# A change to a kernel

A Trainium2 kernel in raw Bass. Each change is traced through the code before it is run; then its result is given, and at the end why.

## The inputs

From the reference program:

~~~python
kernel_name = 'mk_gps_d2_gnn_r8_21a7ee'
~~~

The reference program's inputs, by name, type and shape:

~~~text
x: float32 [1250, 512]
src: int32 [20000]
dst: int32 [20000]
edge_attr_8: float32 [20000, 8]
L0_gnn_ln_g: float32 [512]
L0_gnn_ln_b: float32 [512]
L0_gnn_Wq: float32 [512, 512]
L0_gnn_bq: float32 [512]
L0_gnn_Wk: float32 [512, 512]
L0_gnn_bk: float32 [512]
L0_gnn_Wv: float32 [512, 512]
L0_gnn_bv: float32 [512]
L0_gnn_W1: float32 [512, 512]
L0_gnn_b1: float32 [512]
L0_gnn_W2: float32 [512, 512]
L0_gnn_b2: float32 [512]
L0_mix_Wqkv: float32 [1536, 512]
L0_mix_Wout: float32 [512, 512]
L0_mix_bout: float32 [512]
L0_ffn_Wg: float32 [512, 8]
L0_ffn_bg: float32 [8]
L0_ffn_W1: float32 [8, 512, 256]
L0_ffn_b1: float32 [8, 256]
L0_ffn_W2: float32 [8, 256, 512]
L0_ffn_b2: float32 [8, 512]
L1_gnn_W1l: float32 [512, 512]
L1_gnn_b1l: float32 [512]
L1_gnn_W1r: float32 [512, 512]
L1_gnn_W2l: float32 [512, 512]
L1_gnn_b2l: float32 [512]
L1_gnn_W2r: float32 [512, 512]
L1_gnn_ln1_w: float32 [512]
L1_gnn_ln1_b: float32 [512]
L1_gnn_ln2_w: float32 [512]
L1_gnn_ln2_b: float32 [512]
L1_mix_Wq: float32 [512, 512]
L1_mix_Wk: float32 [512, 512]
L1_mix_Wv: float32 [512, 512]
L1_mix_Wo: float32 [512, 512]
L1_mix_bo: float32 [512]
L1_mix_proj: float32 [266, 64]
L1_ffn_Wg: float32 [512, 16]
L1_ffn_bg: float32 [16]
L1_ffn_We: float32 [16, 512, 512]
L1_ffn_be: float32 [16, 512]
~~~

## The kernel

This version passes the check below. Parts that the changes do not touch are left out, as marked.

~~~python
from collections import namedtuple
from contextlib import ExitStack
import concourse.bass as bass
from concourse import mybir
import numpy as np
P = 128
N = 1250
D = 512
E = 20000
H = 8
HD = D // H
NT = 10
NP = NT * P
LAST = N - (NT - 1) * P
KC = D // P
GRP = [(0, 4), (4, 4), (8, 2)]
CH = [(0, 512), (512, 512), (1024, 256)]
EP = 125
ET = E // EP
ST = 176
TILES = 166
# ... lines 22 to 33 stand in the diff
F32 = mybir.dt.float32
F32R = mybir.dt.float32r
BF16 = mybir.dt.bfloat16
F16 = mybir.dt.float16
I32 = mybir.dt.int32
# ... lines 39 to 42 left out
def constants():
# ... lines 44 to 57 left out
    c[:, 648:650] = (i[:, None] // HD) == np.arange(2)[None, :]
    c[:, 656:784] = (i[:, None] // HD) == (i[None, :] // HD)
    c[:, 784:792] = np.arange(8)
    c[:8, 792 + 128:792 + 136] = np.eye(8)
    c[:, 1056:1056 + BITS] = 2.0 ** np.arange(BITS)
    return c, np.broadcast_to(np.arange(NP, dtype=np.float16), (P, NP)).copy()
class Build:
# ... lines 65 to 70 stand in the diff
        nc = self.nc
        self.stage = n = self.stage + 1
        def sb(name, shape, dt=F32):
            self.where[name] = -(-nc.sbuf_base // 32) * 32
            return ctx.enter_context(nc.sbuf_tensor(f"s{n}_{name}", shape, dt))
        ps = lambda name, shape, dt=F32: ctx.enter_context(nc.psum_tensor(f"s{n}_{name}", shape, dt))
        self.held = held = []
        ctx.callback(self.clear, held)
        s = namedtuple("Semaphores", sems)(*[self.semaphore(f"{n}_{self.stage}") for n in sems.split()])
        return sb, ps, s
    def clear(self, held):
        if held:
            self.nc.clear_and_free_semaphores(held)
            self.nc.all_engine_barrier()
# ... lines 85 to 90 stand in the diff
        n[0] += 1
        ins.then_inc(sem, 1)
        eng.wait_ge(sem, n[0])
# ... lines 94 to 116 left out
def product(nc, dst, lhs, rhs, first=True, last=True):
# ... lines 118 to 120 left out
def product3(nc, dst, lh, ll, rh, rl):
    return product(nc, dst, lh + ll + lh, rh + rh + rl)
def tile(x, t):
    return [x[:, c, t * P:(t + 1) * P] for c in range(x.shape[1])]
def chunks(w, c0=0, cw=D):
    return [w[:, c, c0:c0 + cw] for c in range(w.shape[1])]
def transposes(nc, fill, rows, ident, t0, nt, c):
    dst = fill.take()
    for t in range(nt):
        last = nc.tensor.transpose(dst[:, t * P:(t + 1) * P], rows[:, t0 + t, c * P:(c + 1) * P], ident)
# ... lines 131 to 176 left out
        return self.nc.scalar.activation(out, rows, ACT.Identity, scale=self.ln[:, n % 4, 2:3], bias=self.ln[:, n % 4, 3:4])
def row_chunks(w):
    return w.rearrange("(c p) n -> p c n", p=P)
def bcast(v, parts=P):
    return v.rearrange("(a n) -> a n", a=1).broadcast_to([parts, v.shape[0]])
def prepare(b, top):
    nc, a = b.nc, b.a
    psb, _, _ = b.tools(top, "")
    b.cst = psb("cst", [P, 1056 + BITS])
# ... lines 186 to 188 left out
    b.cols = psb("cols", [P, 28])
    b.deg = psb("deg", [P, NT])
    b.few = psb("few", [1, 1], I32)
    b.R0 = psb("R0", [P, NT, D])
    b.xnT = psb("xnT", [P, KC, NP])
    b.rs = psb("rs", [P, NT])
# ... lines 195 to 215 stand in the diff
        oh = sb("oh", [P, ET, HI + LO], BF16)
        xn_reg = sb("xn_rows", [P, NT * D])
# ... lines 218 to 223 stand in the diff
        hist = hist_reg[:HI, :].rearrange("p (l t) -> p l t", l=LO)
        lnb = b.over("hist", "lnb", [P, KC, P])
        cum_reg = sb("cum", [P, LO * ET])
# ... lines 227 to 232 left out
        identb = sb("identb", [P, P], BF16)
        before = sb("before", [EP, EP], BF16)
        picks = [sb(f"pick{i}", [EP, 3, WB]) for i in range(2)]
        hilo = b.over("pick0", "hilo", [EP, 2, ET], I32)
# ... lines 237 to 239 left out
        pos = sb("pos", [EP, 3, 12], I32)
        bank = [ps(f"bank{i}", [P, D]) for i in range(8)]
# ... lines 242 to 245 left out
        HISTS, TURNS = ET // 32, ET // 8
        THREES = [(t, min(3, ET - t)) for t in range(0, ET, 3)]
# ... lines 248 to 250 left out
        block = ctx.enter_context(nc.Block())
        @block.sync
        def _(sp):
            sp.dma_start(ids_i[:, 0, :], a["src"].rearrange("(p t) -> p t", p=EP)).then_inc(s.ids_in, 16)
# ... lines 255 to 274 stand in the diff
                    sp.wait_ge(s.kv_sb, n + 1)
                    sp.dma_start(PROJ[i][2][j * P:(j + 1) * P, :], kvs[:, n % 4, :]).then_inc(kv_out[n % 4], 16)
# ... lines 277 to 280 left out
        def _(pool):
            nc.gpsimd.memset(pad[:, :, :], 0.0).then_inc(s.zero_in, 1)
            pool.wait_ge(s.zero_in, 1)
            nc.gpsimd.memset(ohT[64:HI + LO, :, EP:WB], 0.0).then_inc(s.zero_in, 1)
            pool.wait_ge(s.zero_in, 2)
            for j in (0, 3):
                last = nc.gpsimd.memset(pad[:, :, j:j + 1], -1.0)
# ... lines 288 to 293 stand in the diff
                    pool.wait_ge(s.ids, t // 12 + 1)
                nc.gpsimd.indirect_dma_start(
                    out=b.rec_dram, out_offset=bass.IndirectOffsetOnAxis(ap=rowid[:, t:t + 1], axis=0),
                    in_=rec[:, t, :], in_offset=None).then_inc(b.scattered, 16)
        @block.scalar
        def _(act):
            n = [0]
            def take():
                n[0] += 1
                act.wait_ge(s.tp, n[0])
                return bank[(n[0] - 1) % 4]
            for k in range(HISTS):
                src = take()
                nc.scalar.activation(hist[:, :, 32 * k:32 * k + 32], src[:HI, :].rearrange("p (t l) -> p l t", t=32),
                                     ACT.Copy).then_inc(s.tp_free, 1)
            act.wait_ge(s.stats, 1)
            nc.scalar.activation(ln[:, 0, :], ln[:, 0, :], ACT.Sqrt).then_inc(s.roots, 1)
            for g in range(TURNS):
                src = take()
                nc.scalar.activation(ohT[:, 8 * g:8 * g + 8, 0:EP],
                                     src[:, :].bitcast(BF16)[:HI + LO, :].rearrange("p (t e) -> p t e", t=8)[:, :, 0:EP],
                                     ACT.Copy).then_inc(s.tp_free, 1)
# ... lines 316 to 330 left out
        def _(dve):
# ... lines 332 to 356 left out
            dve.wait_ge(s.tp_free, HISTS)
# ... lines 358 to 372 left out
            link(v.scalar_tensor_tensor(out=off[:, 2:3], in0=totals[:HI, 258:259], scalar=float(P), in1=off[:, 1:2],
                                        op0=ALU.mult, op1=ALU.add))
            v.tensor_copy(b.starts[0:1, 0:10], totals[0:1, 264:274])
            link(v.scalar_tensor_tensor(out=cum, in0=cum, scalar=off[:, 2:3], in1=hist, op0=ALU.add, op1=ALU.subtract))
            dve.wait_ge(s.zero_in, 2)
# ... lines 378 to 388 stand in the diff
                t0 = 12 * g
                nt = sum(k for _, k in GROUPS[g])
                for t, k in GROUPS[g]:
                    src = bank[4 + n[0] % 4][:EP, 0:k * WB].rearrange("p (t e) -> p t e", t=k)
# ... lines 393 to 397 left out
                    v.tensor_tensor(pick[:, 0:k, EP:WB].rearrange("p t (i l) -> p t i l", i=2),
                                    src[:, :, EP:WB].rearrange("p t (i l) -> p t i l", i=2),
                                    oh[:EP, t:t + k, HI:].unsqueeze(2).broadcast_to([EP, k, 2, LO]), ALU.mult).then_inc(s.mm_free, 1)
                    dve.wait_ge(s.mm_free, n[0])
                    last = v.tensor_reduce(place_f[:, t - t0:t - t0 + k], pick[:, 0:k, :], AX.X, ALU.add)
                link(last)
# ... lines 404 to 410 stand in the diff
                n[0] += 1
                dve.wait_ge(s.mm, n[0])
                if t < 0:
                    dve.wait_ge(w_in[i], 32)
# ... lines 415 to 420 left out
                v.scalar_tensor_tensor(out=kvs[:, j % 4, :], in0=src[:, :], scalar=b.rs[:, t:t + 1],
                                       in1=bias[:, i, :], op0=ALU.mult, op1=ALU.add).then_inc(s.kv_sb, 1)
                dve.wait_ge(s.kv_sb, j + 1)
# ... lines 424 to 429 left out
            place(1)
            dve.wait_ge(s.gb_in, 16)
# ... lines 432 to 438 stand in the diff
                place(g)
                for i, t in fills_after(g):
                    project(i, t)
        @block.tensor
        def _(pe):
# ... lines 444 to 454 left out
            for k in range(HISTS):
                dst = take()
                for i in range(32):
                    t = 32 * k + i
                    if t % (ET // 4) == 0:
                        pe.wait_ge(s.onehot, 1 + t // (ET // 4))
# ... lines 461 to 488 left out
            for t0, nt in GRP:
                pe.wait_ge(s.xn, t0 + nt)
                for c in range(KC):
# ... lines 492 to 494 left out
                    last.then_inc(s.tp, 1)
            for g in range(2, len(GROUPS)):
                places(g)
                if g == 2:
                    pe.wait_ge(s.lnb, 1)
                    pe.wait_ge(s.tp_free, n[0])
                for i, t in fills_after(g):
                    if t < 0:
                        pe.wait_ge(w_in[i], 32)
                    dst = fill()
                    for c in range(KC):
                        last = nc.tensor.matmul(dst[:, :], lnb[:, c, :] if t < 0 else xgT[:, c, t * P:(t + 1) * P], w[i][:, c, :],
                                                start=(c == 0), stop=(c == KC - 1))
                    last.then_inc(s.mm, 1)
def linear_attention(b, top):
    nc, a, cst = b.nc, b.a, b.cst
# ... lines 511 to 522 stand in the diff
        qT = sb("qT", [P, KC, NP])
        nmax = sb("nmax", [P, KC])
# ... lines 525 to 534 stand in the diff
        degm = sb("degm", [P, 2])
        WORDS = TILES // BITS + 1
        begin = sb("begin", [1, NT - 1])
        step = b.over("q", "step", [1, WORDS * BITS, NT - 1])
        steps = sb("steps_f", [1, WORDS * BITS + WORDS])
        deg_dram = nc.dram_tensor("deg_dram", (3, NP), F32).ap()
        THREES = [(t, min(3, ET - t)) for t in range(0, ET, 3)]
        bank = [ps(f"bank{i}", [P, D]) for i in range(8)]
# ... lines 543 to 550 stand in the diff
                             ).then_inc(s.deg_out, 16)
            sp.wait_ge(s.deg_out, 48)
            with nc.allow_non_contiguous_dma("node degrees, one word each"):
# ... lines 554 to 561 stand in the diff
            for t in range(SORTED_EARLY, ET):
                nc.gpsimd.indirect_dma_start(
                    out=b.rec_dram, out_offset=bass.IndirectOffsetOnAxis(ap=b.rowid[:, t:t + 1], axis=0),
                    in_=b.rec[:, t, :], in_offset=None).then_inc(b.scattered, 16)
            pool.wait_ge(b.scattered, 16 * ET)
        @block.tensor
        def _(pe):
            na, nd = [0], [0]
            def fill_a():
                n = na[0]
                na[0] += 1
                if n >= 4:
                    pe.wait_ge(s.fa_free, n - 3)
                return bank[n % 4]
            def fill_d():
                n = nd[0]
                nd[0] += 1
                if n == 3:
                    pe.wait_ge(s.dst_sb, 1)
                if n >= 4:
# ... lines 582 to 608 stand in the diff
                    dst = fill_a()
                    for t in range(nt):
                        last = nc.tensor.transpose(dst[:, t * P:(t + 1) * P], kT[:, m, (t0 + t) * P:(t0 + t + 1) * P], ident)
                    last.then_inc(s.fa, 1)
            for t0, nt in GRP:
                pe.wait_ge(s.qn, t0 + nt)
                for m in range(KC):
# ... lines 616 to 618 left out
                    last.then_inc(s.fa, 1)
            pe.wait_ge(s.v_in, NT)
            pe.wait_ge(s.krow, 3 * KC)
# ... lines 622 to 628 left out
            for m in range(KC):
                pe.wait_ge(s.ctx_in, m + 1)
                for c0, cw in CH:
                    dst = fill_a()
                    nc.tensor.matmul(dst[:, 0:cw], cx[:, m, :], qT[:, m, c0:c0 + cw], start=True, stop=True).then_inc(s.fa, 1)
            pe.wait_ge(s.degmax, 1)
            nc.tensor.transpose(bank[7][0:1, 0:P], degm[:, 0:1], ident).then_inc(s.dst_ps, 1)
        @block.scalar
        def _(act):
            n = [0]
            def empty(out, shape, sem):
                act.wait_ge(s.fa, n[0] + 1)
                src = bank[n[0] % 4][:, 0:shape]
                if len(out.shape) == 3:
                    src = src.rearrange("p (t d) -> p t d", d=out.shape[2])
# ... lines 644 to 652 stand in the diff
                                     accum_out=ksum[:, m:m + 1]).then_inc(s.kexp, 1)
            for t in range(NT):
                act.wait_ge(s.qsub, t + 1)
                nc.scalar.activation(q[:, t, :], q[:, t, :], ACT.Exp).then_inc(s.qexp, 1)
                empty(v[:, t, :], D, None)
            act.wait_ge(s.fa_free, n[0])
# ... lines 659 to 662 left out
            act.wait_ge(s.fa_free, n[0])
            act.sem_inc(s.krow, 3 * KC)
# ... lines 665 to 667 left out
            act.wait_ge(s.fa_free, n[0])
            act.sem_inc(s.qT_in, 3 * KC)
            for m in range(KC):
                for c0, cw in CH:
                    empty(b.xnT[:, m, c0:c0 + cw], cw, None)
            act.wait_ge(s.fa_free, n[0])
        @block.vector
        def _(dve):
# ... lines 676 to 681 stand in the diff
            link(nc.vector.tensor_reduce(steps[:, 0:WORDS * BITS], step[:, :, :], AX.X, ALU.add))
            by_word = steps[:, 0:WORDS * BITS].rearrange("p (w i) -> p w i", w=WORDS)
# ... lines 684 to 696 stand in the diff
            each = lambda x: x.unsqueeze(2).broadcast_to([P, H, HD])
            def normalise(t):
                dve.wait_ge(s.qexp, t + 1)
# ... lines 700 to 707 stand in the diff
                nc.vector.tensor_tensor(heads(q[:, t, :]), heads(bank[4 + t % 4][:, :]), each(hm[:, t, 0, :]),
                                        ALU.subtract).then_inc(s.qsub, 1)
# ... lines 710 to 716 left out
            for m in range(KC):
                dve.wait_ge(s.fd, NT + m + 1)
                nc.vector.scalar_tensor_tensor(out=cx[:, m, :], in0=bank[4 + (NT + m) % 4][:, 0:P], scalar=rsum[:, m:m + 1],
                                               in1=cst[:, 656:784], op0=ALU.mult, op1=ALU.mult).then_inc(s.ctx_in, 1)
            dve.wait_ge(s.deg_in, 48)
            link(nc.vector.tensor_tensor(b.deg[:, :], deg3[:, 0, :], deg3[:, 1, :], ALU.add))
            link(nc.vector.tensor_tensor(b.deg[:, :], b.deg[:, :], deg3[:, 2, :], ALU.add))
            nc.vector.tensor_reduce(degm[:, 0:1], b.deg[:, :], AX.X, ALU.max).then_inc(s.degmax, 1)
            dve.wait_ge(s.dst_ps, 2)
# ... lines 726 to 731 stand in the diff
    for t in range(TILES):
        if t:
# ... lines 734 to 736 left out
def edge_scores(b, top):
    nc, a = b.nc, b.a
    psb, _, _ = b.tools(top, "")
    b.AT = psb("AT", [P, NT, NP], F32R)
    b.AT_dram = nc.dram_tensor("AT_dram", (P, NT, NP), F32).ap()
    b.vals = psb("vals", [P, NT, D])
    b.den = psb("den", [P, NT, 3 * H])
    b.fold = top.enter_context(ExitStack())
    psb, _, _ = b.tools(b.fold, "")
    b.last_stored = b.semaphore("last_stored")
    b.w12 = psb("w12", [P, KC, D])
# ... lines 748 to 762 stand in the diff
        away = [sb(f"away{i}", [P, 4 * P], BF16) for i in range(2)]
        ohT = [sb(f"ohT_{i}", [P, 4 * P]) for i in range(2)]
        prod = [sb(f"prod{i}", [P, D]) for i in range(4)]
        kbuf = [sb(f"kbuf{i}", [P, D]) if i % 2 else b.over("vals", f"kbuf{i}", [P, D], F32, i // 2 * D) for i in range(KB)]
        v_out = [b.semaphore(f"v_out{i}") for i in range(2)]
        wv = b.over("AT", "wv", [P, KC, D], F32, KC * NP)
# ... lines 769 to 773 left out
        psD = [ps(f"psD{i}", [P, D]) for i in range(2)]
        psQ = [ps(f"psQ{i}", [P, D]) for i in range(4)]
        recs, W, cst = b.recs, b.W, b.cst
        quad = lambda v: range(4 * v, min(4 * v + 4, TILES))
# ... lines 778 to 786 stand in the diff
            for j in range(NT):
                sp.wait_ge(s.v_sb, j + 1)
                sp.dma_start(b.v_dram[j * P:(j + 1) * P, :], vrow[:, j % 2, :]).then_inc(v_out[j % 2], 16)
            sp.wait_ge(s.vs, NT + 1)
            sp.dma_start(b.w1T[:, :, :], row_chunks(a["L0_gnn_W1T"])).then_inc(b.w12_in, 16)
            sp.dma_start(b.w2[:, :, :], row_chunks(a["L0_gnn_W2"])).then_inc(b.w12_in, 16)
            for i in range(2):
# ... lines 794 to 803 stand in the diff
                                             in_offset=bass.IndirectOffsetOnAxis(ap=recs[:, t, 2:3].bitcast(I32), axis=0)
                                             ).then_inc(arrived[t % KB], 16)
        @block.scalar
        def _(act):
            def one_hots(v):
                w = P * len(quad(v))
                act.wait_ge(s.dist, v + 1)
                nc.scalar.activation(away[v % 2][:, 0:w], psD[v % 2][:, 0:w], ACT.Square, bias=cst[:, 603:604], scale=-1.0).then_inc(s.away, 1)
                if v >= 2:
                    act.wait_ge(s.qe, 4 * v - 4)
                act.wait_ge(s.away, v + 1)
                nc.scalar.activation(ohT[v % 2][:, 0:w], away[v % 2][:, 0:w], ACT.Relu, bias=cst[:, 129:130], scale=-1.0).then_inc(s.ohT, 1)
            act.wait_ge(s.ids, 1)
            nc.scalar.activation(idsT[:, :], psD[1][0:QUADS, :], ACT.Copy).then_inc(s.idsT, 1)
# ... lines 818 to 820 left out
        def _(dve):
            nc.vector.tensor_copy(b.identb[:, :], cst[:, 0:128]).then_inc(s.identb, 1)
# ... lines 823 to 827 left out
            def values(k):
# ... lines 829 to 837 left out
                nc.vector.scalar_tensor_tensor(out=vrow[:, j % 2, :], in0=psV[k % 2][:, :], scalar=b.rs[:, j:j + 1],
                                               in1=bv[:, :], op0=ALU.mult, op1=ALU.add).then_inc(s.v_sb, 1)
                dve.wait_ge(s.v_sb, j + 1)
                nc.vector.engine_nop().then_inc(s.vs_free, 1)
            for t in range(TILES):
# ... lines 843 to 845 left out
                dve.wait_ge(s.qe, t + 1)
                dve.wait_ge(arrived[t % KB], 16 * (t // KB + 1))
                if t >= 4:
                    dve.wait_ge(s.red, t - 3)
                nc.vector.tensor_tensor(prod[t % 4][:, :], psQ[t % 4][:, :], kbuf[t % KB][:, :], ALU.mult).then_inc(s.prod, 1)
# ... lines 851 to 853 left out
            dve.wait_ge(s.red, TILES)
        @block.tensor
        def _(pe):
# ... lines 857 to 864 stand in the diff
            def distances(v):
                if v >= 2:
                    pe.wait_ge(s.away, v - 1)
                nc.tensor.matmul(psD[v % 2][:, :], b.identb[0:QUADS, v:v + 1].broadcast_to([QUADS, P]), idsT[:, :],
                                 start=True, stop=True).then_inc(s.dist, 1)
            pe.wait_ge(s.idsT, 1)
            distances(0)
            for v in range(QUADS):
                if v + 1 < QUADS:
                    distances(v + 1)
                pe.wait_ge(s.ohT, v + 1)
                for i in quad(v):
                    t, g = next(group)
                    if t >= 4:
                        pe.wait_ge(s.prod, t - 3)
                    lhs = ohT[v % 2][:, (t % 4) * P:(t % 4 + 1) * P]
                    nc.tensor.matmul(psQ[t % 4][:, :], lhs, q_rows[:, bass.ds(g, 1), :].rearrange("p t d -> p (t d)"), start=True,
                                     stop=True).then_inc(s.qe, 1)
# ... lines 883 to 892 left out
def edge_softmax(b, top):
    nc, cst = b.nc, b.cst
# ... lines 895 to 897 left out
    psb, _, _ = b.tools(b.ring, "")
    b.vbuf = [psb(f"vbuf{i}", [P, D]) for i in range(VB)]
    b.v_arrived = [b.semaphore(f"v_in{i}") for i in range(VB)]
    with ExitStack() as ctx:
        sb, ps, s = b.tools(ctx, "c srep_s tpw tps evac ends sel selc carried squared minus back spread tb fin less fw fw_free row1")
# ... lines 903 to 907 left out
        T = sb("T", [P, G, P])
# ... lines 909 to 918 left out
        bank = [ps(f"sb{i}", [P, D]) for i in range(8)]
        W, recs = b.W, b.recs
# ... lines 921 to 930 left out
        def _(dve):
# ... lines 932 to 978 left out
            def subtract(n):
# ... lines 980 to 1068 left out
def edge_sums(b, top):
    nc = b.nc
    with ExitStack() as ctx:
        sb, ps, s = b.tools(ctx, "zeroed made0 made1 oh0 oh1 used ready kept counts rounded stored split cv wo_in w12h woh")
        vbuf, arrived, VB = b.vbuf, b.v_arrived, len(b.vbuf)
        made, oh_s = (s.made0, s.made1), (s.oh0, s.oh1)
        zeros = sb("zeros", [P, D])
# ... lines 1076 to 1093 left out
        recs, W = b.recs, b.W
# ... lines 1095 to 1178 left out
        def _(act):
# ... lines 1180 to 1189 left out
            for j in range(NT):
# ... lines 1191 to 1208 left out
                c0 = 0 if j < NT - 1 else D
# ... lines 1210 to 1223 left out
def attention_out(b, top):
    nc, a, cst = b.nc, b.a, b.cst
    ident = cst[:, 0:128]
    b.route = top.enter_context(ExitStack())
    psb, _, _ = b.tools(b.route, "")
    b.wall = psb("wall", [P, EXP0, 4 * D])
    b.rows = b.over("den", "rows", [P, BLOCKS], I32, 128)
# ... lines 1231 to 1234 left out
    with ExitStack() as ctx:
        sb, ps, s = b.tools(ctx, "fa fa_free fd fd_free fv fv_half fv_free lg lg_free pf pf_free b_in listed routed g_in normed biased stats sd scaled xf cv cp "
# ... lines 1237 to 1243 left out
        b.wl = b.over("w12", "wl", [P, KC, D])
# ... lines 1245 to 1259 left out
        b.pos, b.best = b.over("den", "pos", [P, NT, 2], I32), b.over("den", "best", [P, NT, 2], F32, 24)
# ... lines 1261 to 1271 left out
        bank = [ps(f"bank{i}", [P, D]) for i in range(8)]
        _, _, z = b.tools(ctx, "xt xts hid hb gel ht hts sec ysb wl_in")
# ... lines 1274 to 1276 left out
        over = lambda name, shape, words: b.over("xnT", name, shape, F32, words)
# ... lines 1278 to 1286 left out
        vals, R0, mixT = b.vals, b.R0, b.xnT
# ... lines 1288 to 1555 left out
        def _(pe):
            fv = Filler(pe, bank[0:2], s.fv, s.fv_free)
            fa = Filler(pe, bank[2:3], s.fa, s.fa_free)
# ... lines 1559 to 1579 left out
            for t in range(NT + 2):
# ... lines 1581 to 1586 left out
                if t < NT:
                    dst = fd.take()
                    pe.wait_ge(s.mixl, t + 1)
                    xh, xl = chunks(mixh, 0, P), tile(mixl, t)
                    product(nc, dst[:, :], xh + xl + xh, chunks(woh) * 2 + chunks(wol), last=False).then_inc(s.wo_used, 1)
                    pe.wait_ge(s.fv_free, t + 1)
                    xh, xl = chunks(vTh[t % 2], 0, P), chunks(vTl[t % 2], 0, P)
# ... lines 1594 to 1662 left out
def sage(b, top):
    nc, a, cst = b.nc, b.a, b.cst
    ident = cst[:, 0:128]
    with ExitStack() as ctx:
        sb, ps, s = b.tools(ctx, "fa fa_free fy fy_half fy_free fd fd_free stats sd scaled xn z_in hn hw hb h1 cv  "
                                "mid at_in w_in b_in lnv_in x3a wv_in wk_in whi wll wrl xf xlo x_out xh xl wvh wvl wkh wkl fv fv_free b2_in c24 cbt cbs b_hi b_st bb bbs acc")
        sb("w_reg", [P, 5 * D])
        wl, wr = b.wl, b.wr
# ... lines 1671 to 1683 left out
        bank = [ps(f"bank{i}", [P, D]) for i in range(8)]
        R0, xn, xnT, AT = b.R0, b.vals, b.xnT, b.AT
        GB = 4
        g_in = [b.semaphore(f"g_in{i}") for i in range(GB)]
# ... lines 1688 to 1694 left out
        T = [P, KC, NP]
        xh, xl = b.xh, b.xl = b.over("h", "xh", T, F32R), b.over("xnT", "xl", T, F32R)
# ... lines 1697 to 1699 left out
        wk = b.over("AT", "wk", [P, KC, D], F32, 2 * KC * NP)
# ... lines 1701 to 1742 left out
        def _(pe):
            fa = Filler(pe, bank[:2], s.fa, s.fa_free)
# ... lines 1745 to 1815 left out
        def _(act):
            fa = Emptier(act, bank[:2], s.fa, s.fa_free)
# ... lines 1818 to 1846 left out
            for layer, rows in ((0, h), (1, xn)):
# ... lines 1848 to 1854 left out
                for t in range(NT + 1):
# ... lines 1856 to 1870 left out
                    if layer and 4 <= t < 4 + len(CH):
                        act.wait_ge(xT_in[t - 4], 16)
                        c0, cw = CH[t - 4]
# ... lines 1874 to 1884 left out
        def _(dve):
# ... lines 1886 to 1932 left out
            for layer, out in ((0, h), (1, xn)):
# ... lines 1934 to 1940 left out
                for t in range(NT + 3):
# ... lines 1942 to 1949 left out
                    if layer and 5 <= t < 5 + len(CH):
                        c0, cw = CH[t - 5]
# ... lines 1952 to 2007 left out
def performer(b, top):
    nc, a, cst = b.nc, b.a, b.cst
# ... lines 2010 to 2013 left out
    with ExitStack() as ctx:
        sb, ps, s = b.tools(ctx, "w_in whs wls wos p_in p_zero ones_in bo biased cv "
# ... lines 2016 to 2019 left out
        T = [P, KC, NP]
# ... lines 2021 to 2028 left out
        xh, xl, v32 = b.xh, b.xl, b.v32
        assert b.where["xh_reg"] == b.where_xh and b.where["v_reg"] == b.where_v32
        qp = [b.over("vals", f"qp{i}", [P, 3, D], F32, i * 3 * D) for i in range(2)]
        cx = b.over("v_reg", "cx", [P, 36, HD])
# ... lines 2033 to 2047 left out
        we_in = [b.semaphore(f"we_in{c}") for c in range(KC)]
# ... lines 2049 to 2063 left out
        fh, fl = b.over("AT", "fh", T, F32R, KC * NP), b.over("xnT", "fl", T, F32R)
        wes, weh, wel = b.over("AT", "wes", [P, KC, D], F32, 2 * KC * NP), b.over("E0", "weh", [P, KC, D], F32R), b.over("ks", "wel", [P, KC, D], F32R)
# ... lines 2066 to 2071 stand in the diff
        twin = [banks[:, 2 * i:2 * i + 2, 0:M] for i in range(3)]
        R0 = b.R0
        valid = lambda t: P if t < NT - 1 else LAST
        GH = [(t0, nt, h) for t0, nt in GRP for h in range(H)]
        block = ctx.enter_context(nc.Block())
        @block.sync
        def _(sp):
            W = ("L1_mix_Wq", "L1_mix_Wo")
# ... lines 2080 to 2083 left out
            sp.dma_start(wg[:, :, :], row_chunks(a["L1_ffn_Wg"])).then_inc(s.g_in, 16)
            sp.dma_start(bg[:, :], bcast(a["L1_ffn_bg"], 1)).then_inc(s.g_in, 16)
            sp.wait_ge(s.used, NT)
            for i in range(2):
                if i:
                    sp.wait_ge(s.wls, i)
                sp.dma_start(wst[:, :, :], row_chunks(a[W[i]])).then_inc(s.w_in, 16)
# ... lines 2091 to 2371 left out
        def _(dve):
# ... lines 2373 to 2476 left out
            for c in range(KC):
                dve.wait_ge(s.weh, c + 1)
                v.tensor_tensor(wel[:, c, :], wes[:, c, :], weh[:, c, :], ALU.subtract).then_inc(s.wel, 1)
# ... lines 2480 to 2491 left out
def lay_out(inputs):
    arrays = {}
    for name in _INS:
        if name.endswith("T") and name not in inputs:
            arrays[name] = np.ascontiguousarray(np.asarray(inputs[name[:-1]]).T)
        else:
            arrays[name] = np.ascontiguousarray(inputs[name])
# ... lines 2499 to 2504 stand in the diff
        b = Build(nc, a, out)
        for stage in STAGES[:stages]:
# ... lines 2507 to 2509 left out
def kernel(**inputs):
# ... lines 2511 to 2513 left out
    arrays = lay_out(inputs)
# ... lines 2515 to 2519 left out
~~~

## The check

Each version is built for the chip and then run in the instruction-level simulator with its race detector on. The run must end, and the outputs must be finite and agree with the reference within bounds. A version can fail by a data race, a semaphore race, a deadlock, NaN or inf, wrong values, a read of memory that it has not written, or a refusal by the build. The simulator fills memory that was never written with NaN and refuses most reads of bytes that still belong to an earlier tile. The race detector takes semaphore waits and drains, with what follows from them, as order. Queue order serves between TensorE's matmuls and transposes, except in the row-tile case below; on another engine it does not order a compute instruction's write after an earlier compute instruction's read, whatever the distance. It also counts as data races, when nothing orders them, two engines on one PSUM bank and 32-partition quadrant, reads included; two matmuls from different row tiles of one tiling mode into one bank and quadrant; and two Pool instructions in which different Q7 cores both read or both write the same 16 partitions, the cores being counted from each operand's start partition. A wait on an engine's compute instruction covers its earlier compute instructions. Most reads of SBUF or PSUM bytes last written under another tensor's name are refused, padding included.

## Change 1, to the kernel above

~~~diff
--- before.py
+++ after.py
@@ -22,12 +22,15 @@
 BITS = 24
 RW = 12
 HI, LO = 80, 16
-SORTED_EARLY = 76
+SORTED_EARLY = 88
 M = 266
+KB = 8
+RECS_IN_Q = 1424
 MC = [(0, 128), (128, 128), (256, 10)]
 EXP0, HID0 = 8, 256
 BLOCKS = (2 * N + EXP0 * (P - 1)) // P
 EXP1 = 16
+SPARE = (P - EP) * ET
 SCALE = float(HD) ** -0.5
 BIG = 1.0e30
 LN_EPS = 1e-5
@@ -65,6 +68,7 @@
     def __init__(self, nc, a, out):
         self.nc, self.a, self.out, self.stage = nc, a, out, 0
         self.where = {}
+        self.lasting = []
     def over(self, name, new, shape, dt=F32, words=0):
         return self.nc.alloc_sbuf_tensor_at(f"s{self.stage}_{new}", shape, dt, offset=self.where[name] + 4 * words)
     def tools(self, ctx, sems):
@@ -85,6 +89,9 @@
     def semaphore(self, name):
         self.held.append(self.nc.alloc_semaphore(name))
         return self.held[-1]
+def lasting(b, name):
+    b.lasting.append(b.nc.alloc_semaphore(name))
+    return b.lasting[-1]
 def chain(eng, sem):
     n = [0]
     def link(ins):
@@ -195,21 +202,22 @@
     b.q_dram = nc.dram_tensor("q_dram", (NP, D), F32).ap()
     b.k_dram = nc.dram_tensor("k_dram", (NP, D), F32).ap()
     b.v_dram = nc.dram_tensor("v_dram", (NP, D), F32).ap()
-    b.rec_dram = nc.dram_tensor("rec_dram", (P * ST, RW), F32).ap()
+    b.rec_dram = nc.dram_tensor("rec_dram", (P * ST + SPARE, RW), F32).ap()
+    b.by_lane = b.rec_dram[0:P * ST].rearrange("(p t) w -> p t w", p=P)
     cst = b.cst
     ident = cst[:, 0:128]
     b.sort = top.enter_context(ExitStack())
-    psb, _, so = b.tools(b.sort, "scattered")
-    b.scattered = so.scattered
+    psb, _, _ = b.tools(b.sort, "")
+    b.scattered, b.wk_in, b.loaded, b.loaded1 = (lasting(b, n) for n in ("scattered", "wk_in", "loaded", "loaded1"))
     psb("xg_reg", [P, KC * NP])
     b.xgT = xgT = b.over("xg_reg", "xgT", [P, KC, NP])
-    b.rec = rec = psb("rec", [EP, ET, RW])
-    b.rowid = rowid = psb("rowid", [EP, ET], I32)
+    b.rec = rec = psb("rec", [P, ET, RW])
+    b.rowid = rowid = psb("rowid", [P, ET], I32)
     b.ids_i = ids_i = psb("ids_i", [EP, 2, ET], I32)
     with ExitStack() as ctx:
         sb, ps, s = b.tools(ctx, "cst_in iota_in x_in ids_in ew_in gb_in zeroed stats roots root2 scaled xn tp tp_free onehot "
                                 "chain_v counted offs_ps based pairs mm mm_free ids rec_ready pad_ready zero_in "
-                                "pad_out kv_sb consts lnb")
+                                "pad_out kv_sb consts lnb spare_in xn_used")
         w_in = [b.semaphore(f"w_in{i}") for i in range(2)]
         kv_out = [b.semaphore(f"kv_out{i}") for i in range(4)]
         WB = EP + 2 * LO
@@ -218,6 +226,7 @@
         xn = xn_reg[:, :].rearrange("p (t d) -> p t d", t=NT)
         kvs = xn_reg[:, 0:4 * D].rearrange("p (j d) -> p j d", j=4)
         pad = b.over("xn_rows", "pad", [P, ST // 4, RW])
+        wk = b.wk = b.over("xn_rows", "wk", [P, KC, D], F32, 4 * D)
         ohT = sb("ohT", [HI + LO, ET, WB], BF16)
         base = [ohT[:HI, :, EP + i * LO:EP + (i + 1) * LO] for i in range(2)]
         hist_reg = sb("hist", [P, LO * ET], BF16)
@@ -255,20 +264,25 @@
             sp.dma_start(cst[:, :], a["c_cst"]).then_inc(s.cst_in, 16)
             sp.dma_start(ids_i[:, 1, :], a["dst"].rearrange("(p t) -> p t", p=EP)).then_inc(s.ids_in, 16)
             sp.dma_start(b.R0[:, 0:NT - 1, :], a["x"][0:FULL].rearrange("(t p) d -> p t d", p=P)).then_inc(s.x_in, 16)
+            sp.dma_start(rowid[EP:P, :], a["c_spare"]).then_inc(s.spare_in, 16)
+            sp.dma_start(rec[EP:P, :, :].rearrange("p t w -> p (t w)"), a["c_none"]).then_inc(s.spare_in, 16)
             sp.wait_ge(s.zeroed, 1)
             sp.dma_start(b.R0[0:LAST, NT - 1, :], a["x"][FULL:N]).then_inc(s.x_in, 16)
             sp.dma_start(b.cols[:, :], a["c_cols"]).then_inc(s.gb_in, 16)
             sp.wait_ge(s.pad_ready, 1)
             for j in range(4):
-                sp.dma_start(b.rec_dram.rearrange("(p t) w -> p t w", p=P)[:, j * ST // 4:(j + 1) * ST // 4, :],
+                sp.dma_start(b.by_lane[:, j * ST // 4:(j + 1) * ST // 4, :],
                              pad[:, :, :]).then_inc(s.pad_out, 16)
-            sp.dma_start(rec[:, :, 4:RW], a["edge_attr_8"].rearrange("(p t) h -> p t h", p=EP)).then_inc(s.ew_in, 16)
+            sp.dma_start(rec[:EP, :, 4:RW], a["edge_attr_8"].rearrange("(p t) h -> p t h", p=EP)).then_inc(s.ew_in, 16)
             sp.dma_start(w[0][:, :, :], row_chunks(a[PROJ[0][0]])).then_inc(w_in[0], 16)
             sp.dma_start(bias[:, 0, :], bcast(a[PROJ[0][1]])).then_inc(w_in[0], 16)
             sp.dma_start(b.iota_h[:, :], a["c_iota"]).then_inc(s.iota_in, 16)
             sp.wait_ge(s.based, 1)
             sp.dma_start(w[1][:, :, :], row_chunks(a[PROJ[1][0]])).then_inc(w_in[1], 16)
             sp.dma_start(bias[:, 1, :], bcast(a[PROJ[1][1]])).then_inc(w_in[1], 16)
+            sp.wait_ge(s.xn_used, 1)
+            sp.wait_ge(s.tp, HISTS + TURNS + KC * len(GRP))
+            sp.dma_start(wk[:, :, :], row_chunks(a["L0_mix_WqkvT"])[:, :, D:2 * D]).then_inc(b.wk_in, 16)
             for i in range(2):
                 for j in range(NT):
                     n = i * NT + j
@@ -288,6 +302,7 @@
             last.then_inc(s.pad_ready, 1)
             pool.wait_ge(s.rec_ready, 1)
             pool.wait_ge(s.ew_in, 16)
+            pool.wait_ge(s.spare_in, 32)
             pool.wait_ge(s.pad_out, 64)
             for t in range(SORTED_EARLY):
                 if t % 12 == 0:
@@ -378,11 +393,11 @@
             by_tile = cum.rearrange("p l t -> p t l")
             link(v.tensor_scalar(base[0], by_tile, MAGIC, -MAGIC, ALU.add, ALU.add))
             v.tensor_tensor(base[1], by_tile, base[0], ALU.subtract).then_inc(s.based, 1)
-            v.tensor_copy(rec[:, :, 1], ids_i[:, 1, :])
-            v.tensor_copy(rec[:, :, 2].bitcast(I32), ids_i[:, 1, :])
-            v.tensor_copy(rec[:, :, 3], ids_i[:, 0, :])
+            v.tensor_copy(rec[:EP, :, 1], ids_i[:, 1, :])
+            v.tensor_copy(rec[:EP, :, 2].bitcast(I32), ids_i[:, 1, :])
+            v.tensor_copy(rec[:EP, :, 3], ids_i[:, 0, :])
             link(v.tensor_scalar(hilo[:, 0, :], ids_i[:, 0, :], P - 1, None, ALU.bitwise_and))
-            link(v.tensor_copy(rec[:, :, 0], hilo[:, 0, :]))
+            link(v.tensor_copy(rec[:EP, :, 0], hilo[:, 0, :]))
             v.engine_nop().then_inc(s.rec_ready, 1)
             n = [0]
             def place(g):
@@ -404,7 +419,7 @@
                 link(v.tensor_copy(pos[:, 0, 0:nt], place_f[:, 0:nt]))
                 v.tensor_scalar(pos[:, 1, 0:nt], pos[:, 0, 0:nt], 7, None, ALU.logical_shift_right)
                 link(v.tensor_scalar(pos[:, 2, 0:nt], pos[:, 0, 0:nt], P - 1, None, ALU.bitwise_and))
-                v.scalar_tensor_tensor(out=rowid[:, t0:t0 + nt], in0=pos[:, 2, 0:nt], scalar=float(ST), in1=pos[:, 1, 0:nt],
+                v.scalar_tensor_tensor(out=rowid[:EP, t0:t0 + nt], in0=pos[:, 2, 0:nt], scalar=float(ST), in1=pos[:, 1, 0:nt],
                                        op0=ALU.mult, op1=ALU.add).then_inc(s.ids, 1)
             def project(i, t):
                 src = bank[4 + n[0] % 4]
@@ -432,7 +447,8 @@
             v.tensor_copy(lnb[:, :, :], b.cols[:, KC:2 * KC].unsqueeze(2).broadcast_to([P, KC, P])).then_inc(s.lnb, 1)
             for t in range(NT):
                 dve.wait_ge(s.xn, t + 1)
-                v.tensor_tensor(b.R0[:, t, :], b.R0[:, t, :], xn[:, t, :], ALU.add)
+                last = v.tensor_tensor(b.R0[:, t, :], b.R0[:, t, :], xn[:, t, :], ALU.add)
+            last.then_inc(s.xn_used, 1)
             dve.wait_ge(s.root2, 1)
             link(v.reciprocal(b.rs[:, :], ln[:, 3, :]))
             for g in range(2, len(GROUPS)):
@@ -511,12 +527,17 @@
     ident = cst[:, 0:128]
     with ExitStack() as ctx:
         sb, ps, s = b.tools(ctx, "fa fa_free fd fd_free kmax kexp qsub qexp qn v_in krow qT_in ctx_in cv ca "
-                                "dst_oh dst_ps dst_sb deg_out deg_in degmax q_in")
-        w_in = [b.semaphore(f"mw_in{i}") for i in range(3)]
-        sb("w_reg", [P, 3 * KC * D])
-        w = [b.over("w_reg", f"w{i}", [P, KC, D], F32, i * KC * D) for i in range(3)]
+                                "dst_oh dst_ps dst_sb deg_out deg_in degmax q_in xh xl wh wl")
+        w_in = [b.semaphore(f"mw_in{i}") for i in range(2)]
+        sb("w_reg", [P, 2 * KC * D])
+        w = [b.over("w_reg", f"w{i}", [P, KC, D], F32, i * KC * D) for i in range(2)]
+        wl = [b.over("w_reg", f"wl{i}", [P, KC, D], F32R, i * KC * D) for i in range(2)]
         b.q_rows = b.over("w_reg", "q_rows", [P, NT, D])
         kT = sb("kT", [P, KC, NP])
+        cx = sb("cx", [P, KC, P])
+        sb("wk_early", [P, KC, D])
+        wk = b.wk
+        assert b.where["wk_early"] == b.where["xn_rows"] + 4 * 4 * D
         q = sb("q", [P, NT, D])
         v = sb("v", [P, NT, D])
         krow = sb("krow", [P, NT, D])
@@ -525,10 +546,13 @@
         ksum = sb("ksum", [P, KC])
         rsum = sb("rsum", [P, KC])
         hm = sb("hm", [P, NT, 3, H])
-        cx = sb("cx", [P, KC, P])
+        xh, xl = b.over("qT", "xh", [P, KC, NP], F32R), b.over("xnT", "xl", [P, KC, NP], F32R)
+        wh = [b.over("krow", f"wh{i}", [P, KC, D], F32R, i * KC * D) for i in range(2)]
+        b.recs_early = b.over("q", "recs_early", [P, ST, RW], F32, RECS_IN_Q)
+        b.where["recs_early"] = b.where["q"] + 4 * RECS_IN_Q
         HB, LB = 40, 32
         oh_hi = b.over("krow", "dst_hi", [P, ET * HB], BF16)
-        oh_lo = b.over("krow", "dst_lo", [P, ET, LB], BF16, ET * HB // 2)
+        oh_lo = b.over("v", "dst_lo", [P, ET, LB], BF16)
         hilo = sb("hilo", [EP, 2, ET], I32)
         deg_hl = sb("deg_hl", [3 * HB, 3 * LB])
         deg3 = sb("deg3", [P, 3, NT])
@@ -543,8 +567,8 @@
         block = ctx.enter_context(nc.Block())
         @block.sync
         def _(sp):
-            for i in (1, 0, 2):
-                sp.dma_start(w[i][:, :, :], row_chunks(a["L0_mix_WqkvT"])[:, :, i * D:(i + 1) * D]).then_inc(w_in[i], 16)
+            for i in range(2):
+                sp.dma_start(w[i][:, :, :], row_chunks(a["L0_mix_WqkvT"])[:, :, 2 * i * D:(2 * i + 1) * D]).then_inc(w_in[i], 16)
             sp.wait_ge(s.dst_sb, 1)
             for i in range(3):
                 sp.dma_start(deg_dram[i].rearrange("(h l) -> h l", l=LB), deg_hl[i * HB:(i + 1) * HB, i * LB:(i + 1) * LB]
@@ -554,8 +578,12 @@
                 for i in range(3):
                     sp.dma_start(deg3[:, i, :], deg_dram[i].rearrange("(t p) -> p t", p=P)).then_inc(s.deg_in, 16)
             sp.wait_ge(s.fd, NT)
-            sp.wait_ge(s.fa, 3 * KC + NT)
+            sp.wait_ge(s.fa, 6 * KC + NT)
             sp.dma_start(b.q_rows[:, :, :], b.q_dram.rearrange("(t p) d -> p t d", p=P)).then_inc(s.q_in, 16)
+            sp.wait_ge(s.fa, 9 * KC + NT)
+            sp.wait_ge(b.scattered, 16 * ET)
+            sp.dma_start(b.recs_early[:, 0:KB, :], b.by_lane[:, 0:KB, :]).then_inc(b.loaded, 16)
+            sp.dma_start(b.recs_early[:, KB:ST, :], b.by_lane[:, KB:ST, :]).then_inc(b.loaded1, 16)
             sp.wait_ge(s.q_in, 16)
         @block.gpsimd
         def _(pool):
@@ -582,27 +610,26 @@
                     pe.wait_ge(s.fd_free, n - 3)
                 return bank[4 + n % 4]
             def rows(dst, wi, t, sem):
-                for c in range(KC):
-                    last = nc.tensor.matmul(dst[:, :], b.xnT[:, c, t * P:(t + 1) * P], w[wi][:, c, :], start=(c == 0), stop=(c == KC - 1))
-                last.then_inc(sem, 1)
-            pe.wait_ge(w_in[1], 16)
-            for m in range(KC):
-                for c0, cw in CH:
+                pe.wait_ge(s.wl, wi + 1)
+                product3(nc, dst[:, :], tile(xh, t), tile(xl, t), chunks(wh[wi]), chunks(wl[wi])).then_inc(sem, 1)
+            pe.wait_ge(b.wk_in, 16)
+            for n, (c0, cw) in enumerate(CH):
+                for m in range(KC):
                     dst = fill_a()
                     for c in range(KC):
-                        last = nc.tensor.matmul(dst[:, 0:cw], w[1][:, c, m * P:(m + 1) * P], b.xnT[:, c, c0:c0 + cw],
+                        last = nc.tensor.matmul(dst[:, 0:cw], wk[:, c, m * P:(m + 1) * P], b.xnT[:, c, c0:c0 + cw],
                                                 start=(c == 0), stop=(c == KC - 1))
                     last.then_inc(s.fa, 1)
-            pe.wait_ge(s.dst_oh, 1)
-            for t, k in THREES:
-                last = nc.tensor.matmul(bank[7][:k * HB, 0:k * LB], oh_hi[:EP, t * HB:(t + k) * HB],
-                                        oh_lo[:EP, t:t + k, :], start=(t == 0), stop=(k < 3), skip_group_check=True)
-            last.then_inc(s.dst_ps, 1)
-            pe.wait_ge(w_in[0], 16)
-            pe.wait_ge(w_in[2], 16)
+                if n == 0:
+                    pe.wait_ge(s.dst_oh, 1)
+                    for t, k in THREES:
+                        last = nc.tensor.matmul(bank[7][:k * HB, 0:k * LB], oh_hi[:EP, t * HB:(t + k) * HB],
+                                                oh_lo[:EP, t:t + k, :], start=(t == 0), stop=(k < 3), skip_group_check=True)
+                    last.then_inc(s.dst_ps, 1)
             for t in range(NT):
+                pe.wait_ge(s.xl, min(t // 4, 2) + 1)
                 rows(fill_d(), 0, t, s.fd)
-                rows(fill_a(), 2, t, s.fa)
+                rows(fill_a(), 1, t, s.fa)
             for m in range(KC):
                 pe.wait_ge(s.kexp, m + 1)
                 for t0, nt in GRP:
@@ -644,9 +671,16 @@
                 n[0] += 1
                 nc.scalar.activation(out, src, ACT.Copy).then_inc(s.fa_free, 1)
             link = chain(act, s.ca)
-            for m in range(KC):
-                for c0, cw in CH:
+            for c0, cw in CH:
+                nc.scalar.activation(xh[:, :, c0:c0 + cw], b.xnT[:, :, c0:c0 + cw], ACT.Copy).then_inc(s.xh, 1)
+            for part, (c0, cw) in enumerate(CH):
+                for m in range(KC):
                     empty(kT[:, m, c0:c0 + cw], cw, None)
+                    if part == 1 and m % 2 == 0:
+                        i = m // 2
+                        act.wait_ge(w_in[i], 16)
+                        act.wait_ge(s.dst_ps, 1)
+                        nc.scalar.activation(wh[i][:, :, :], w[i][:, :, :], ACT.Copy).then_inc(s.wh, 1)
             for m in range(KC):
                 act.wait_ge(s.kmax, m + 1)
                 nc.scalar.activation(kT[:, m, 0:N], kT[:, m, 0:N], ACT.Exp, bias=nmax[:, m:m + 1],
@@ -676,6 +710,11 @@
             link = chain(dve, s.cv)
             nc.vector.tensor_scalar(hilo[:, 0, :], b.ids_i[:, 1, :], 5, None, ALU.logical_shift_right)
             link(nc.vector.tensor_scalar(hilo[:, 1, :], b.ids_i[:, 1, :], LB - 1, None, ALU.bitwise_and))
+            nc.vector.tensor_tensor(oh_hi[:EP, :].rearrange("p (t h) -> p t h", h=HB), hilo[:, 0, :].unsqueeze(2).broadcast_to([EP, ET, HB]),
+                                    cst[:EP, 128:128 + HB].unsqueeze(1).broadcast_to([EP, ET, HB]), ALU.is_equal)
+            nc.vector.tensor_tensor(oh_lo[:EP, :, :], hilo[:, 1, :].unsqueeze(2).broadcast_to([EP, ET, LB]),
+                                    cst[:EP, 128:128 + LB].unsqueeze(1).broadcast_to([EP, ET, LB]),
+                                    ALU.is_equal).then_inc(s.dst_oh, 1)
             link(nc.vector.tensor_copy(begin[:, :], b.starts[0:1, 1:NT]))
             link(nc.vector.tensor_tensor(step[:, :, :], b.iota_h[0:1, 0:WORDS * BITS].unsqueeze(2).broadcast_to([1, WORDS * BITS, NT - 1]),
                                          begin[:, :].unsqueeze(1).broadcast_to([1, WORDS * BITS, NT - 1]), ALU.is_equal))
@@ -684,13 +723,22 @@
             link(nc.vector.tensor_tensor(by_word, by_word, cst[0:1, 1056:1056 + BITS].unsqueeze(1).broadcast_to([1, WORDS, BITS]), ALU.mult))
             link(nc.vector.tensor_reduce(steps[:, WORDS * BITS:], by_word, AX.X, ALU.add))
             nc.vector.tensor_copy(b.steps[:, :], steps[:, WORDS * BITS:])
-            nc.vector.tensor_tensor(oh_hi[:EP, :].rearrange("p (t h) -> p t h", h=HB), hilo[:, 0, :].unsqueeze(2).broadcast_to([EP, ET, HB]),
-                                    cst[:EP, 128:128 + HB].unsqueeze(1).broadcast_to([EP, ET, HB]), ALU.is_equal)
-            nc.vector.tensor_tensor(oh_lo[:EP, :, :], hilo[:, 1, :].unsqueeze(2).broadcast_to([EP, ET, LB]),
-                                    cst[:EP, 128:128 + LB].unsqueeze(1).broadcast_to([EP, ET, LB]),
-                                    ALU.is_equal).then_inc(s.dst_oh, 1)
+            def x_low(n):
+                c0, cw = CH[n]
+                dve.wait_ge(s.xh, n + 1)
+                dve.wait_ge(s.fa, KC * (n + 1))
+                nc.vector.tensor_tensor(xl[:, :, c0:c0 + cw], b.xnT[:, :, c0:c0 + cw], xh[:, :, c0:c0 + cw],
+                                        ALU.subtract).then_inc(s.xl, 1)
+            x_low(0)
+            dve.wait_ge(s.dst_ps, 1)
+            nc.vector.tensor_copy(deg_hl[:, :], bank[7][:3 * HB, 0:3 * LB]).then_inc(s.dst_sb, 1)
+            for i in range(2):
+                dve.wait_ge(s.wh, i + 1)
+                nc.vector.tensor_tensor(wl[i][:, :, :], w[i][:, :, :], wh[i][:, :, :], ALU.subtract).then_inc(s.wl, 1)
+            x_low(1)
+            x_low(2)
             for m in range(KC):
-                dve.wait_ge(s.fa_free, 3 * (m + 1))
+                dve.wait_ge(s.fa_free, 2 * KC + m + 1)
                 nc.vector.memset(kT[:, m, N:NP], 0.0)
                 nc.vector.tensor_reduce(nmax[:, m:m + 1], kT[:, m, 0:N], AX.X, ALU.max, negate=True).then_inc(s.kmax, 1)
             heads = lambda x: x.rearrange("p (h d) -> p h d", h=H)
@@ -700,8 +748,6 @@
                 link(nc.vector.tensor_reduce(hm[:, t, 1, :], heads(q[:, t, :]), AX.X, ALU.add))
                 link(nc.vector.reciprocal(hm[:, t, 2, :], hm[:, t, 1, :]))
                 nc.vector.tensor_tensor(heads(q[:, t, :]), heads(q[:, t, :]), each(hm[:, t, 2, :]), ALU.mult).then_inc(s.qn, 1)
-            dve.wait_ge(s.dst_ps, 1)
-            nc.vector.tensor_copy(deg_hl[:, :], bank[7][:3 * HB, 0:3 * LB]).then_inc(s.dst_sb, 1)
             for t in range(NT):
                 dve.wait_ge(s.fd, t + 1)
                 link(nc.vector.tensor_reduce(hm[:, t, 0, :], heads(bank[4 + t % 4][:, :]), AX.X, ALU.max))
@@ -726,6 +772,7 @@
             link(nc.vector.tensor_reduce(degm[0:1, 1:2], bank[7][0:1, 0:P], AX.X, ALU.max))
             link(nc.vector.tensor_scalar(b.few[:, :], degm[0:1, 1:2], 4096.0, None, ALU.is_le))
     b.sort.close()
+    b.early = b.where["recs_early"]
 def groups_of(b, pe):
     at = pe.alloc_register()
     pe.reg_mov(at, 0)
@@ -748,15 +795,16 @@
     b.b12 = psb("b12", [P, D])
     b.mid = top.enter_context(ExitStack())
     psb, _, _ = b.tools(b.mid, "")
-    b.recs = psb("recs", [P, ST, RW])
+    psb("recs", [P, ST, RW])
+    b.recs = b.recs_early
+    assert b.where["recs"] == b.early
     b.W = psb("W", [P, ST, H])
     b.identb = psb("identb", [P, P], BF16)
     b.w12_in = b.semaphore("w12_in")
     b.w1T, b.w2 = b.over("AT", "w1T", [P, KC, D], F32, KC * NP), b.over("AT", "w2", [P, KC, D], F32, KC * (NP - D))
     with ExitStack() as ctx:
         QUADS = -(-TILES // 4)
-        sb, ps, s = b.tools(ctx, "loaded loaded1 identb ids idsT dist away ohT qe prod red wv_in vs vs_free v_sb")
-        KB = 8
+        sb, ps, s = b.tools(ctx, "identb ids idsT dist away ohT qe prod red wv_in vs vs_free v_sb")
         arrived = [b.semaphore(f"k_in{i}") for i in range(KB)]
         q_rows = b.q_rows
         idsT = sb("idsT", [QUADS, 4 * P], BF16)
@@ -778,9 +826,6 @@
         block = ctx.enter_context(nc.Block())
         @block.sync
         def _(sp):
-            by_lane = b.rec_dram.rearrange("(p t) w -> p t w", p=P)
-            sp.dma_start(recs[:, 0:KB, :], by_lane[:, 0:KB, :]).then_inc(s.loaded, 16)
-            sp.dma_start(recs[:, KB:ST, :], by_lane[:, KB:ST, :]).then_inc(s.loaded1, 16)
             sp.wait_ge(s.qe, 1)
             sp.dma_start(wv[:, :, :], row_chunks(a["L0_gnn_Wv"])).then_inc(s.wv_in, 16)
             sp.dma_start(bv[:, :], bcast(a["L0_gnn_bv"])).then_inc(s.wv_in, 16)
@@ -794,10 +839,10 @@
                 sp.wait_ge(v_out[i], 16 * len(range(i, NT, 2)))
         @block.gpsimd
         def _(pool):
-            pool.wait_ge(s.loaded, 16)
+            pool.wait_ge(b.loaded, 16)
             for t in range(TILES):
                 if t == KB:
-                    pool.wait_ge(s.loaded1, 16)
+                    pool.wait_ge(b.loaded1, 16)
                 if t >= KB:
                     pool.wait_ge(s.prod, t - KB + 1)
                 nc.gpsimd.indirect_dma_start(out=kbuf[t % KB][:, :], out_offset=None, in_=b.k_dram,
@@ -857,8 +902,8 @@
             pe.wait_ge(s.identb, 1)
             b.words = [pe.value_load(b.steps[0:1, w:w + 1], min_val=0, max_val=2 ** BITS - 1) for w in range(TILES // BITS + 1)]
             group = groups_of(b, pe)
-            pe.wait_ge(s.loaded, 16)
-            pe.wait_ge(s.loaded1, 16)
+            pe.wait_ge(b.loaded, 16)
+            pe.wait_ge(b.loaded1, 16)
             for i in range(4):
                 last = nc.tensor.transpose(psD[1][0:QUADS, i * P:(i + 1) * P], recs[:, i:4 * QUADS:4, 0], cst[:, 0:128])
             last.then_inc(s.ids, 1)
@@ -2066,6 +2111,7 @@
         y = b.over("vals", "y", [P, NT, D])
         banks = ps("banks", [P, 8, D])
         bank = [banks[:, i, :] for i in range(8)]
+        b.held.extend(b.lasting)
         sums = bank[6][:, 64:64 + 2 * KC].rearrange("p (c t) -> p c t", c=KC)
         acc = b.over("E0", "acc", [P, D], F32, KC * D)
         turned = [bank[4], bank[5], bank[7]]
@@ -2499,6 +2545,8 @@
     arrays["c_cols"] = np.ascontiguousarray(np.concatenate(
         [np.asarray(inputs[n]).reshape(-1, P) for n in ("L0_gnn_ln_g", "L0_gnn_ln_b", "L0_gnn_b1", "L0_ffn_b1")]).T)
     arrays["c_cst"], arrays["c_iota"] = constants()
+    arrays["c_spare"] = (P * ST + np.arange(SPARE, dtype=np.int32)).reshape(P - EP, ET)
+    arrays["c_none"] = np.zeros((P - EP, ET * RW), np.float32)
     return arrays
 def build_program(nc, a, out, stages=99):
     with ExitStack() as top:
~~~

### Trace

1. Hunks, in order.
- Constants: `SORTED_EARLY` 88, `KB` global, `RECS_IN_Q` 1424, `SPARE` = 3·160 = 480.
- `lasting` semaphores: `scattered`, `wk_in`, `loaded`, `loaded1`, freed in `performer`.
- `prepare`: `rec_dram` gains 480 rows; `rec` and `rowid` go to 128 partitions, with 125..127 loaded from `c_spare` and `c_none`; `wk` lies over `xn_rows` at word 2048; new `spare_in`, `xn_used`.
- `linear_attention`: two staged weights; `wl` over `w_reg`, `xh` over `qT`, `xl` over `xnT`, `wh` over `krow`, `oh_lo` over `v`, `recs_early` over `q`; `cx` moved; `product3` in `rows`; the K loop becomes chunk-major; records load early.
- `edge_scores`: `b.recs = b.recs_early`, address assert, waits on `b.loaded`.
- `lay_out`: two constants.

2. Spare rows. `c_spare` holds 22528..23007, and `rec_dram` has 128·176+480 = 23008 rows, so every index is in bounds and unique. Pool waits `spare_in` 32, the full count of both DMAs. Vector writes go to `[:EP]` only. Both scatter operands are initialised.

3. `wk` load. It covers words 2048..4095 of `xn_rows`, which are `xn` tiles 4..7; `kvs` keeps 0..2047. The Vector readers are closed by `sp.wait_ge(s.xn_used, 1)`. The TensorE transposes are closed by `s.tp` ≥ 5+20+12 = 37, which matches the printed HISTS, TURNS and GRP loops; any other `s.tp` increments sit in lines left out. `pad` spans 44·12 = 528 words, below `wk`. No cycle arises: `xn_used` fires before the `project` calls that need `kv_out`. `b.wk_in` is awaited in the next stage and survives the clear.

4. `s.fa` count in the new order. K products give 1..12 (chunk n ends at 4(n+1)), V rows 13..22, K transposes 23..34, q transposes 35..46, context products 47..58.
- `6*KC+NT` = 34 is past the last `rows`, and the Vector writes of `wl` precede those through `s.wl`, so `q_rows` may overwrite `w_reg`.
- `9*KC+NT` = 46 is the last read of `q`, so `recs_early` may overwrite it. `step` over `q` is ordered through the Vector chain and `s.qn`.
- `dve.wait_ge(s.fa_free, 2*KC+m+1)`: fill 9+m is chunk 2 of `kT[:, m]`, and it covers the earlier ScalarE copies.

5. Deadlock in the new front part? TensorE runs fills 1..4 and then waits `dst_oh`, which Vector posts early. ScalarE posts `xh` 1..3, empties 1..5, waits `dst_ps` 1 (posted before fill 5), writes `wh[0]`, and writes `wh[1]` after empty 7. Vector runs `x_low(0)` at `fa` 4, the degree copy, `wl` 1 and 2, `x_low(1)` at `fa` 8 and `x_low(2)` at `fa` 12. The K fills need only `fa_free`, so every wait is reachable. In the rows, `fill_a` 13 needs `fa_free` 9, which is already passed. Fill 17 (t = 4) needs empty 13, which follows `qsub` 1; Vector reaches it after `kmax`. The chain runs through.

6. `xl` overwrites `xnT` in place. Its readers are the K matmuls of chunk n, closed by `dve.wait_ge(s.fa, KC*(n+1))`, and the `xh` copy, closed by `s.xh`. Tile t waits `s.xl` = t//4+1: t = 0 needs 1, t = 4 needs 2, t = 9 needs 3, matching CH. The later ScalarE writes `empty(b.xnT…)` follow `fa` 47 and rewrite all 1280 columns under the name `xnT`. `xl` lies exactly on its input, so there is no partial overlap.

7. `wh` overwrites `oh_hi` (3200 words of `krow`). `act.wait_ge(s.dst_ps, 1)` covers the TensorE reads and, through `dst_oh`, the Vector writes. `wl[i]` overwrites `w[i]` after `s.wh` i+1. `rows` waits `s.wl` wi+1, which implies `wh`. The later `krow` and `qT` writes by ScalarE wait for `fa` ≥ 23 and ≥ 35, beyond all reads of `wh` and `xh`. `v` overwrites `oh_lo` after `fa` 13, which follows the histogram matmuls on TensorE. These overlaps are ordered.

8. PSUM. The histogram writes bank 7, and Vector copies it after `dst_ps` 1; `fill_d` with n = 3 waits `dst_sb`. The K fills use banks 0..3. No two engines share a bank unordered. The `product3` body accumulates 12 matmuls; `product` is left out.

9. Address assert for `wk_early`, per partition in bytes. Both stages begin at the same base B, after `ids_i`.
- `prepare`: `oh` = 160·96·2 = 30720, so `xn_rows` = B+30720 and the target is B+38912, if no other allocation stands in lines 214..216. The diff shows only semaphores and `WB` there.
- `linear_attention`: `w_reg` 16384 + `kT` 20480 + `cx` 2048 = 38912. The assert holds.

10. Address assert for `recs`. Let X be the base after `rs`.
- Sort area: `xg_reg` 20480 + `rec` 7680 + `rowid` 640 + `ids_i` 1280 = 30080.
- `q` = X+30080+38912+8192 = X+77184. Adding 4·1424 = 5696 gives X+82880.
- `edge_scores`: `AT` 51200 + `vals` 20480 + `den` 960 + `w12` 8192 + `b12` 2048 = 82880. The assert holds.
- `recs_early` needs 1424+2112 = 3536 words of the 5120 in `q`. All later reads use the name `recs_early`.

11. Space. `w_reg` loses 8192 bytes and `wk_early` adds 8192; partition counts reserve the same bytes. No growth occurs. `q_rows` needs 20480 bytes over a 16384-byte `w_reg`, so it runs 4096 bytes into `kT[:, 0, 0:1024]`. Is `kT` still live? Its last printed readers are the K transposes, finished at `fa` 34, which is the new wait. ScalarE's Exp writes precede those through `kexp`, and the Vector memset and max precede them through `kmax`. That explains the raised count, and it closes the overlap.

12. Loads that stay in flight across the stage end. SP waits only `q_in`, so the `recs_early` DMAs may land during `edge_scores`. They write X+82880..91328, which that stage touches only as `recs`. Pool waits `b.loaded` 16 and, at t = 8, `b.loaded1`; TensorE waits both. Other readers of `recs` lie in lines left out. The scatters into `rec_dram` are closed by `sp.wait_ge(b.scattered, 16*ET)` = 2560, the total of 88+72 DMAs, which cannot be met early. The pad fill precedes them through `pad_out`.

13. The first 88 scatters read `rec` and `rowid`, which persist. The wait `s.ids` t//12+1 reaches 8 at t = 84, within the 14 groups of up to 12 tiles. In `performer`, `b.held` is that stage's list, so the lasting semaphores clear long after their last waits.

14. Values. The three-term split drops only the low·low term, and K stays in fp32. Weight slices are 0:D for q and 2D:3D for v, and `rows` uses index 1 for v. `product3` with F32R operands is used elsewhere in the kernel.

15. Weighing. No fault was found, and both asserts resolve to the byte. The riskiest new access is the `q_rows` DMA spilling into `kT`, closed by `sp.wait_ge(s.fa, 6 * KC + NT)`. Next comes `recs_early` over `q`, closed by `sp.wait_ge(s.fa, 9 * KC + NT)`. The remaining risk is a race in lines left out. The version is expected to pass.

Verdict before the run: it passes the check (chance of passing: 77 in 100).

### Result

The version passed the check. It also gave the right result on a Trainium2 chip.

## Why change 1 passed

A near version read memory that it had not written, or went out of bounds:

~~~text
RuntimeError: Attempt to read data for sbuf tensor s4_wk_early (id: 51) accessed memory that's potentially conflicting with
  - s3_wk_51 (line 73, 
~~~

From that version to this one:

~~~diff
--- before.py
+++ after.py
@@ -227,5 +227,5 @@
         kvs = xn_reg[:, 0:4 * D].rearrange("p (j d) -> p j d", j=4)
         pad = b.over("xn_rows", "pad", [P, ST // 4, RW])
-        wk = b.over("xn_rows", "wk", [P, KC, D], F32, 4 * D)
+        wk = b.wk = b.over("xn_rows", "wk", [P, KC, D], F32, 4 * D)
         ohT = sb("ohT", [HI + LO, ET, WB], BF16)
         base = [ohT[:HI, :, EP + i * LO:EP + (i + 1) * LO] for i in range(2)]
@@ -536,5 +536,6 @@
         kT = sb("kT", [P, KC, NP])
         cx = sb("cx", [P, KC, P])
-        wk = sb("wk_early", [P, KC, D])
+        sb("wk_early", [P, KC, D])
+        wk = b.wk
         assert b.where["wk_early"] == b.where["xn_rows"] + 4 * 4 * D
         q = sb("q", [P, NT, D])
@@ -795,5 +796,6 @@
     b.mid = top.enter_context(ExitStack())
     psb, _, _ = b.tools(b.mid, "")
-    b.recs = psb("recs", [P, ST, RW])
+    psb("recs", [P, ST, RW])
+    b.recs = b.recs_early
     assert b.where["recs"] == b.early
     b.W = psb("W", [P, ST, H])
~~~

The weakest places are two buffers that one stage loads and the next stage reads: `wk` and `recs_early`. The deciding rule comes from the check: most reads of SBUF or PSUM bytes last written under another tensor's name are refused.

`prepare` writes the K weights by DMA through `wk = b.wk = b.over("xn_rows", "wk", …, 4 * D)`. `linear_attention` only reserves the room with `sb("wk_early", …)` and reads through `wk = b.wk`, so writer and reader share one tensor. The assert pins the room to those bytes: 16384 + 20480 + 2048 = 38912 = 30720 + 8192. `pe.wait_ge(b.wk_in, 16)` orders the read on a semaphore that survives the stage's clear.

The near version read through `wk = sb("wk_early", …)`, a tensor never written under that name. Its message names the pair: a read of `s4_wk_early` conflicting with `s3_wk_51`. Address and wait were unchanged, so the bytes were likely right and the refusal is the checker's; no chip run of that version is shown.

`b.recs = b.recs_early` does the same for the records at 82880 bytes past `rs`. The near version's `b.recs = psb("recs", …)` would likely be refused the same way; not run, as the run stopped earlier.

The trace in hindsight. Steps 4, 9, 10 and 11 carried the forecast: the `s.fa` counts 34 and 46, both asserts (38912, 82880) and the 4096-byte spill of `q_rows` into `kT` recount correctly. Step 10 closed the name question for `recs_early`. For `wk`, steps 3 and 9 checked order and address but never the name, so `wk = b.wk`, one of the lines that separate this version from the near one, went unnamed, and step 15 ranked other risks first. Left-out lines underlay step 3 (the count 37), step 8 (`product`), step 12 (other readers of `recs`) and step 14. The pass settles these for the checker, including the race doubt of step 15.

To carry over. When a load moves into an earlier stage and a later stage reads those SBUF bytes, check that the reader uses the very tensor the DMA wrote. A matching address assert and a semaphore wait do not satisfy the check, for most reads, if the later stage reads through a newly allocated name.
